# A change to a kernel

A Trainium2 kernel in raw Bass. Each change is traced through the code before it is run; then its result is given, and at the end why.

## The inputs

From the reference program:

~~~python
kernel_name = 'mk_prb_d2_jaxref_r8_92b0a2'
~~~

The reference program's inputs, by name, type and shape:

~~~text
L0_attn_x: float32 [1, 2048, 128]
L0_attn_norm_weight: float32 [128]
L0_attn_Wk: float32 [64, 128]
L0_attn_Wv: float32 [128, 128]
L0_attn_Wq: float32 [64, 128]
L0_attn_eta: float32 [64]
L0_attn_Wout: float32 [128, 128]
L0_ffn_w_gate: float32 [128, 16]
L0_ffn_w_noise: float32 [128, 16]
L0_ffn_W1: float32 [16, 128, 256]
L0_ffn_b1: float32 [16, 256]
L0_ffn_W2: float32 [16, 256, 128]
L0_ffn_b2: float32 [16, 128]
L1_attn_wq: float32 [1, 128, 128]
L1_attn_wk: float32 [1, 128, 128]
L1_attn_wv: float32 [1, 128, 128]
L1_attn_wo: float32 [128, 128]
L1_ffn_w1_w: float32 [512, 128]
L1_ffn_w1_s: float32 [512]
L1_ffn_w2_w: float32 [512, 128]
L1_ffn_w2_s: float32 [512]
L1_ffn_h1_w: float32 [512, 512]
L1_ffn_h1_s: float32 [512]
L1_ffn_h2_w: float32 [512, 512]
L1_ffn_h2_s: float32 [512]
L1_ffn_w3_w: float32 [128, 512]
L1_ffn_w3_s: float32 [128]
~~~

## The kernel

This version passes the check below. Parts that the changes do not touch are left out, as marked.

~~~python
from contextlib import ExitStack
import numpy as np
import concourse.bass as bass
from concourse import mybir
ALU = mybir.AluOpType
ACT = mybir.ActivationFunctionType
AX = mybir.AxisListType
F32 = mybir.dt.float32
I32 = mybir.dt.int32
F16 = mybir.dt.float16
P = 128
T, D = 2048, 128
NT = T // P
F = 64
HALF = 16
S = T // HALF
# ... lines 17 to 19 left out
N = float(F * D)
BANK = 512
EPS_LN, EPS_RMS, ETA_MIN = 1e-5, 1e-6, 1e-6
# ... lines 23 to 29 left out
LOW = 2.0 ** 11
LIMIT = 2.0 ** 15
C_ID, C_CAUSAL, C_ONES, C_END = 0, 128, 256, 384
RW = L + 2
R_N, R_0, R_CD, R_D, R_G, R_T, R_Q, R_B, R_R, R_E, R_X = range(L, L + 11)
# ... lines 35 to 40 stand in the diff
    c[:, C_ID:C_ID + P] = np.eye(P)
    c[:, C_CAUSAL:C_CAUSAL + P] = np.where(i[None, :] > i[:, None], -1e30, 0.0)
    c[:, C_ONES:C_ONES + P] = 1.0
    return c
class Order:
    def __init__(self, engine, semaphore):
        self.engine, self.semaphore, self.n, self.offset = engine, semaphore, 0, 0
    def did(self, instruction):
        instruction.then_inc(self.semaphore, 1)
        self.n += 1
        return self.n
    def need(self, n):
        self.engine.wait_ge(self.semaphore, n + self.offset)
def program(nc, a, out):
    with ExitStack() as ctx:
        def sb(name, shape, dt=F32):
            return ctx.enter_context(nc.sbuf_tensor(name, shape, dt))
        def sem(name):
            return ctx.enter_context(nc.semaphore(name))
        x = sb("x", [P, NT, D])
        xn = sb("xn", [P, NT, D])
        xT = sb("xT", [P, T])
        con = sb("con", [P, C_END])
        ident = con[:, C_ID:C_ID + P]
        ones = con[:, C_ONES:C_ONES + P]
# ... lines 66 to 72 left out
        w2e = sb("w2e", [P, 2, D])
        b1e = sb("b1e", [P, 2])
        b2e = sb("b2e", [P, D])
        st = sb("st", [P, NT, 6])
        mv = sb("mv", [P, NT, 2])
        lnt = sb("lnt", [P, 7, NT])
        mxb = sb("mxb", [P, 40])
        rsums = sb("rsums", [P, 40])
        small = sb("small", [P, 40])
# ... lines 82 to 86 left out
        wturn, wswap, wskip, wvT2, wo, WVO, s3 = (take(P) for _ in range(7))
        w1T, w2T, w3T = (take(HID) for _ in range(3))
        w3T = w3T.rearrange("p (m e) -> p m e", m=HT4)
        s1, s2, sh1, sh2, s1h, s12 = (take(HT4) for _ in range(6))
        a_tab = at[0]
        HT = take(2 * T).rearrange("p (h t) -> p h t", h=2)
        cosT, sinT = arena[:, a_tab:a_tab + T], arena[:, a_tab + T:a_tab + 2 * T]
        a_blocks = at[0]
        KU = take(SH * 2 * L).rearrange("p (c t i) -> p c t i", c=SH, t=2)
        UXf = take(SH * 2 * (HALF + 1))
        UX = UXf.rearrange("p (c h j) -> p c h j", c=SH, h=2)
# ... lines 98 to 104 stand in the diff
        Gf = take((HALF + 1) * S)
        G = Gf.rearrange("p (j s) -> p j s", j=HALF + 1)
        CC = take(6 * (L + 1) * L)[0:W].rearrange("p (q j t) -> p q j t", q=6, j=L + 1)
        GG = take(L * L)[0:W].rearrange("p (j t) -> p j t", j=L)
        VC = take(L * L)[0:W].rearrange("p (j l) -> p j l", j=L)
        tmpA, tmpB = (Gf[0:W, L * L * i:L * L * (i + 1)].rearrange("p (j t) -> p j t", j=L) for i in range(2))
        tmpC, tmpD = (xrT[0:W, L * L * i:L * L * (i + 1)].rearrange("p (j t) -> p j t", j=L) for i in range(2))
# ... lines 112 to 127 left out
        MW = take(D)
# ... lines 129 to 136 left out
        MS, MQ, DIAG = OJf[0:F, 2 * T:2 * T + D], OJf[0:F, 2 * T + D:2 * T + 2 * D], OJf[:, 2 * T + 2 * D:2 * T + 3 * D]
        MT = OJf[:, 2 * T + 3 * D:2 * T + 3 * D + F]
        g_ = OJf[:, 2 * T + 4 * D:2 * T + 4 * D + 16]
        vt, dv_, d2, sp_ = (g_[:, i:i + 1] for i in range(4))
        kt, su, rs, r2, mean, var, sd, rinv_ = (g_[0:F, i:i + 1] for i in range(4, 12))
# ... lines 142 to 171 left out
        s12a, tern, ends = small[:, 0:HT4], small[:, 4:15], small[:, 16:16 + 3 * HT4]
        sums, reach, tmax, top_, ends_ok, fits = small[:, 28:30], small[:, 30:32], small[:, 32:33], small[:, 33:34], small[:, 34:35], small[:, 35:36]
        low_scale = small[:, 36:37]
        mxs, nbs, rsum, rinv = (lnt[:, i, :] for i in range(2, 6))
        PS = ctx.enter_context(nc.psum_tensor("PS", [P, 8, BANK], F32))
        flag = sb("flag", [1, 1], I32)
        fits_flag = sb("fits_flag", [1, 1], I32)
        x_in = [sem(f"x_in{c}") for c in range(4)]
        early_in, eta_in, moe_in, late_in = sem("early_in"), sem("eta_in"), sem("moe_in"), sem("late_in")
        dve_order, dve_order2, act_order, pool_order, loop_order = (
            sem(n) for n in ("dve_order", "dve_order2", "act_order", "pool_order", "loop_order"))
        var_ready, sd_ready = sem("var_ready"), sem("sd_ready")
        xr_ready, xn_ready, set_once = sem("xr_ready"), sem("xn_ready"), sem("set_once")
        xrt_done, xrt_act, xrt_dve = sem("xrt_done"), sem("xrt_act"), sem("xrt_dve")
        k_done, v_done, kphi_act, vt_ready, vx_ready = sem("k_done"), sem("v_done"), sem("kphi_act"), sem("vt_ready"), sem("vx_ready")
# ... lines 187 to 193 stand in the diff
            sem(n) for n in ("vc_ready", "oj_ready", "b_ready", "sb_ready", "rows_set", "outer_ready"))
        ssq_ready, sigma_ready, w_ready, h_ready = sem("ssq_ready"), sem("sigma_ready"), sem("w_ready"), sem("h_ready")
        wts_ready, wcol_done, uw_ready, mw_done, mw_act = (sem(n) for n in ("wts_ready", "wcol_done", "uw_ready", "mw_done", "mw_act"))
        c0_ready, shift_done, agree_ready, count_done, flag_set = (sem(n) for n in ("c0_ready", "shift_done", "agree_ready", "count_done", "flag_set"))
        ao_done, x1_ready = sem("ao_done"), sem("x1_ready")
        token_ready, state_ready, pred_done, d2_ready, ss_done, s_ready = (
            sem(n) for n in ("token_ready", "state_ready", "pred_done", "d2_ready", "ss_done", "s_ready"))
        rows_ready, sum_done, sq_rows_ready, sq_done, var_s_ready, sd_s_ready = (
            sem(n) for n in ("rows_ready", "sum_done", "sq_rows_ready", "sq_done", "var_s_ready", "sd_s_ready"))
        gmt_done, gmt_act, gmw_done, gmw_act = (sem(n) for n in ("gmt_done", "gmt_act", "gmw_done", "gmw_act"))
        tab_in, small_in, h_in = sem("tab_in"), sem("small_in"), [sem(f"h_in{i}") for i in range(2)]
        var2_ready, sd2_ready, shift_ready, xn2_act, xn2_dve, xt2_done, xt2_act = (
            sem(n) for n in ("var2_ready", "sd2_ready", "shift_ready", "xn2_act", "xn2_dve", "xt2_done", "xt2_act"))
        wvo_done, wvo_act, turn_done, skip_done, skip_act, rope_dve, turned_dve, turned_pool = (
            sem(n) for n in ("wvo_done", "wvo_act", "turn_done", "skip_done", "skip_act", "rope_dve", "turned_dve", "turned_pool"))
        v1_done, v1_act = sem("v1_done"), sem("v1_act")
        s_done, bias_ready, p_ready, pt_done, pt_act, pv_done, pv_read = (
            sem(n) for n in ("s_done", "bias_ready", "p_ready", "pt_done", "pt_act", "pv_done", "pv_read"))
        z_done, tanh_ready, hA_ready = sem("z_done"), sem("tanh_ready"), sem("hA_ready")
        g1_done, g1_act, g2_done, g2_act, y_done, out_ready = (
            sem(n) for n in ("g1_done", "g1_act", "g2_done", "g2_act", "y_done", "out_ready"))
        scales_ready = sem("scales_ready")
        w16_ready, xh_act, xl_ready, gate_high, gate_low, wsq_act, wc_ready, tern_ready, rest_ready, low_ready, pool2_order = (
            sem(n) for n in ("w16_ready", "xh_act", "xl_ready", "gate_high", "gate_low", "wsq_act", "wc_ready", "tern_ready", "rest_ready", "low_ready", "pool2_order"))
        sums_ready, sums_done, reach_ready, fits_ready, fits_done, fits_set = (sem(n) for n in ("sums_ready", "sums_done", "reach_ready", "fits_ready", "fits_done", "fits_set"))
        gw_in, gz_done, gt_ready, ga_ready, gh_done, gb_ready, gy_done, gy_read, net_order = (
            sem(n) for n in ("gw_in", "gz_done", "gt_ready", "ga_ready", "gh_done", "gb_ready", "gy_done", "gy_read", "net_order"))
        out_sem, out_again = sem("out_sem"), sem("out_again")
        def bank(b, rows=P, cols=BANK):
            return PS[0:rows, b, 0:cols]
# ... lines 224 to 241 left out
        def _(sp):
# ... lines 243 to 248 left out
            sp.dma_start(w2e[:], a["L0_ffn_W2"][EXPERT].rearrange("(k p) o -> p k o", p=P)).then_inc(moe_in, 16)
# ... lines 250 to 253 left out
            for dst, n in ((wturn, "w_turn"), (wswap, "w_swap"), (wskip, "w_skip"), (wvT2, "wv_T"), (wo, "L1_attn_wo"), (w1T, "w1_T"), (w2T, "w2_T"),
                           (w3T, "w3_T"), (s1, "s1"), (s2, "s2"), (sh1, "sh1"), (sh2, "sh2")):
                sp.dma_start(dst, a[n]).then_inc(small_in, 16)
            sp.dma_start(s3, a["L1_ffn_w3_s"].rearrange("(o d) -> o d", o=1).broadcast_to([P, D])).then_inc(small_in, 16)
            sp.wait_ge(eo_done, 4)
            for i, n in enumerate(("cos", "sin")):
                sp.dma_start((cosT, sinT)[i], a[n]).then_inc(tab_in, 16)
            sp.wait_ge(x1_ready, 4)
# ... lines 262 to 280 left out
        def _(pe):
            mm, tr = nc.tensor.matmul, nc.tensor.transpose
# ... lines 283 to 299 left out
            for ch in range(4):
                mm(bank(ch), wvT[:, :], xrT[:, ch * BANK:(ch + 1) * BANK], start=True, stop=True).then_inc(v_done, 1)
            pe.wait_ge(late_in, 32)
            pe.wait_ge(vt_ready, 2)
            for hf in range(2):
                for b in range(2):
                    ch = 2 * hf + b
# ... lines 307 to 309 left out
            def values_gram(r):
                b, s0, cnt = V_RUNS[r]
                pe.wait_ge(vt_ready, min((s0 + cnt) * HALF // BANK, 3) + 1)
                pe.wait_ge(vx_ready, (s0 + cnt - 1) * HALF // BANK + 1)
# ... lines 314 to 345 left out
            for b, (r0, cnt, behind) in enumerate(LANE_RUNS):
                for r in range(r0, r0 + cnt):
                    j = (HALF if r == 0 else r - 1) if not behind else r - 1 - HALF
                    i = tr(PS[0:W, b, (r - r0) * 3 * L:(r - r0 + 1) * 3 * L], G[0:3 * L, j, behind:behind + W], ident[0:3 * L, 0:3 * L])
                i.then_inc(lanes_done, 1)
            pe.wait_ge(xn_ready, NT)
            for n in range(NT):
                if n % 4 == 0:
                    pe.wait_ge(lanes_act, n // 4 + 1)
                i = tr(PS[:, n // 4, (n % 4) * P:(n % 4 + 1) * P], xn[:, n, :], ident)
                if n % 4 == 3:
                    i.then_inc(xnt_done, 1)
            pe.wait_ge(lanes_act, 8)
            tr(PS[0:L, 7, 0:F], KU[F:P, SH - 2, 1, :], con[F:P, C_ID + F:C_ID + P])
            mm(PS[0:L, 7, F:F + D], VT[:, T - L:T], woutT[:, :], start=True, stop=True)
            mm(PS[0:L, 7, F + D:F + 2 * D], ones[:, 0:L], woutT[:, :], start=True, stop=True).then_inc(last_done, 1)
            pe.wait_ge(mrow_ready, 1)
            mm(PS[0:L, 6, 0:1], lane[:, MM, :], con[0:W, C_ID + W - 1:C_ID + W], start=True, stop=True).then_inc(neg_done, 1)
            pe.wait_ge(moe_in, 64)
            pe.wait_ge(xnt_act, 4)
            pe.wait_ge(last_act, 3)
            pe.wait_ge(neg_act, 1)
# ... lines 368 to 381 stand in the diff
            mm(PS[0:W - 1, 6, 0:HALF], con[0:W, C_ID + 1:C_ID + W], c0, start=True, stop=True).then_inc(shift_done, 1)
            pe.wait_ge(uw_ready, 2)
            pe.wait_ge(wvo_act, 1)
            mm(PS[0:F, 7, 0:D], UW, VW, start=True, stop=False)
            mm(PS[0:F, 7, 0:D], WM, WSUM, start=False, stop=True).then_inc(mw_done, 1)
            pe.wait_ge(agree_ready, 1)
            mm(PS[0:1, 4, 1:2], agree[0:W - 1, :], con[0:W - 1, C_ONES:C_ONES + 1], start=True, stop=True).then_inc(count_done, 1)
            def general():
# ... lines 390 to 415 stand in the diff
                b = 4 * (c % 2)
                pe.wait_ge(xn2_act, 2 * c + 2)
                pe.wait_ge(xn2_dve, 2 * c + 2)
                if c >= 2:
                    pe.wait_ge(xt2_act, c - 1)
                for n in range(4 * c, 4 * c + 4):
                    i = tr(PS[:, b, (n % 4) * P:(n % 4 + 1) * P], xn[:, n, :], ident)
                i.then_inc(xt2_done, 1)
            def projected(c):
                b = 4 * (c % 2)
                xc = xT[:, c * BANK:(c + 1) * BANK]
# ... lines 427 to 430 left out
                mm(bank(b + 2), wturn, xc, start=True, stop=True).then_inc(turn_done, 1)
                mm(bank(b + 3), wswap, xc, start=True, stop=True).then_inc(turn_done, 1)
                mm(bank(b + 1), wskip, xc, start=True, stop=True).then_inc(skip_done, 1)
            def values(c):
                b = (0, 4, 1, 5)[c]
                pe.wait_ge(*((xt2_act, c + 3) if c < 2 else (skip_act, 2 * c + 2)))
# ... lines 437 to 446 stand in the diff
                    normed(c + 2)
            for c in range(4):
                values(c)
            def gated(u):
                m, c = u % HT4, u // HT4
# ... lines 452 to 462 left out
            def scores(t):
# ... lines 464 to 469 left out
                for k, (gi, c, cnt) in enumerate(groups_of(t)):
# ... lines 471 to 476 left out
                    if last:
                        i = mm(PS[:, k, (cnt - 1) * P:cnt * P], ident, con[:, C_CAUSAL:C_CAUSAL + P], start=False, stop=True)
                    i.then_inc(s_done, 1)
            def turn_round(t, gi, c, cnt):
                pe.wait_ge(p_ready, gi + 1)
                if gi >= 2:
                    pe.wait_ge(pt_act, gi - 1)
                for b in range(c, c + cnt):
                    i = tr(PS[:, 4 + gi % 2, (b - c) * P:(b - c + 1) * P], Pr[t % 2][:, b * P:(b + 1) * P], ident)
# ... lines 486 to 493 stand in the diff
                    i.then_inc(pv_done, 1)
            for t in range(NT + 1):
                if t < NT:
                    scores(t)
                groups = groups_of(t - 1) if t else []
                for g in groups[0:2]:
                    turn_round(t - 1, *g)
                if t < NT:
                    if t == 0:
# ... lines 503 to 517 stand in the diff
            for layer, (wH, wL, sH, sL, done, read) in enumerate(((h1H, h1L, hAH, hAL, g1_done, g1_act), (h2H, h2L, hBH, hBL, g2_done, g2_act))):
                for ch in range(4):
                    cols = slice(ch * BANK, (ch + 1) * BANK)
                    if layer:
                        pe.wait_ge(low_ready, 4 * ch + 4)
                    for m in range(HT4):
                        u = 4 * ch + m
                        if u >= 8:
# ... lines 526 to 533 stand in the diff
                        i.then_inc(done, 1)
            for n in range(NT):
                if n % 4 == 0:
                    pe.wait_ge(low_ready, 16 + n + 4)
                    if n == 0:
                        pe.wait_ge(g2_act, 12)
                if n == 12:
                    pe.wait_ge(fits_ready, 1)
                    mm(PS[0:1, 7, 0:1], fits, con[:, C_ONES:C_ONES + 1], start=True, stop=True).then_inc(fits_done, 1)
# ... lines 543 to 548 left out
            def network():
                pe.wait_ge(gw_in, 32)
                pe.wait_ge(out_ready, 4)
                with pe.Fori(0, 4) as c:
                    xc = xT[:, bass.ds(c * BANK, BANK)]
                    for m in range(HT4):
                        mm(bank(m), w1T[:, m * P:(m + 1) * P], xc, start=True, stop=True)
                        mm(bank(4 + m), w2T[:, m * P:(m + 1) * P], xc, start=True, stop=True).then_inc(gz_done, 1)
# ... lines 557 to 570 left out
        def _(act):
            f = nc.scalar.activation
            o = Order(act, act_order)
            act.dma_start(con[:], a["shape_constants"]).then_inc(early_in, 16)
            act.dma_start(wkT[:], a["WkT"]).then_inc(early_in, 16)
            act.dma_start(wvT[:], a["WvT"]).then_inc(early_in, 16)
            for h in range(2):
                act.wait_ge(var_ready, h + 1)
                f(lnt[:, 0:2, 8 * h:8 * h + 8], lnt[:, 0:2, 8 * h:8 * h + 8], ACT.Sqrt).then_inc(sd_ready, 1)
            act.wait_ge(early_in, 16 * 4)
            for b in range(2):
                act.wait_ge(xrt_done, b + 1)
                f(xrT[:, b * BANK:(b + 1) * BANK], bank(b), ACT.Copy, scale=normw[:, 0:1]).then_inc(xrt_act, 1)
# ... lines 584 to 590 left out
            f(QT, zq, ACT.Relu).then_inc(qphi_act, 1)
            n = o.did(f(QE, zq, ACT.Relu, scale=-1.0))
            o.need(n)
            for h, (c0, c1, d0) in enumerate(((0, K2, 0), (K2, SH, K2 - 1))):
# ... lines 595 to 597 left out
                f(KU[:, c0:c1, 1, 0:HALF], KU[:, c0:c1, 0, 0:HALF], ACT.Copy, scale=etac[:, 0:1]).then_inc(ku_act, 1)
                f(KU[:, d0:c1 - 1, 1, HALF:L], KU[:, d0 + 1:c1, 0, 0:HALF], ACT.Copy, scale=etac[:, 0:1]).then_inc(ku_act, 1)
            f(QE, QE, ACT.Exp, scale=-1.0).then_inc(qphi_act, 1)
            def values_gram(r):
                b, s0, cnt = V_RUNS[r]
                act.wait_ge(vgram_done, r + 1)
                f(G[2 * L:3 * L, :, s0:s0 + cnt].rearrange("p j s -> p s j"), PS[0:L, b, 0:cnt * (HALF + 1)].rearrange("p (s j) -> p s j", s=cnt),
                  ACT.Copy).then_inc(vgram_act, 1)
# ... lines 606 to 622 left out
            for b, (r0, cnt, behind) in enumerate(LANE_RUNS):
                act.wait_ge(lanes_done, b + 1)
                src = PS[0:W, b, 0:cnt * 3 * L].rearrange("p (j q t) -> p q j t", q=3, t=L)
                if behind:
                    i = f(CC[:, 0:3, r0:r0 + cnt, HALF:L], src[:, :, :, 0:HALF], ACT.Copy)
                else:
                    i = f(CC[:, 0:3, r0:r0 + cnt, :], src, ACT.Copy)
                i.then_inc(lanes_act, 1)
            act.wait_ge(q_ready, 1)
            for ch in range(4):
                act.wait_ge(xnt_done, ch + 1)
                f(xT[:, ch * BANK:(ch + 1) * BANK], bank(ch), ACT.Copy).then_inc(xnt_act, 1)
            act.wait_ge(last_done, 1)
            f(U32, PS[0:L, 7, 0:F], ACT.Copy).then_inc(last_act, 1)
            f(VW, PS[0:L, 7, F:F + D], ACT.Copy).then_inc(last_act, 1)
            f(WSUM, PS[0:L, 7, F + D:F + 2 * D], ACT.Copy).then_inc(last_act, 1)
            act.wait_ge(neg_done, 1)
            f(negm, PS[0:L, 6, 0:1], ACT.Copy, scale=-1.0).then_inc(neg_act, 1)
            act.wait_ge(moe_in, 64)
            for h in range(2):
                for ch in range(4):
                    act.wait_ge(eh_done, 4 * h + ch + 1)
                    f(HT[:, h, ch * BANK:(ch + 1) * BANK], bank((4, 0)[h] + ch), ACT.Relu, bias=b1e[:, h:h + 1]).then_inc(eh_act, 1)
            act.wait_ge(b_ready, 1)
# ... lines 647 to 656 stand in the diff
                act.wait_ge(w_ready, j + 1)
                f(HG[:, j + 1, 1:3], WS[:, j, SCAN - 1:SCAN].broadcast_to([W, 2]), ACT.Sqrt).then_inc(h_ready, 1)
            act.wait_ge(wvo_done, 1)
            f(WVO, PS[:, 7, 0:D], ACT.Copy).then_inc(wvo_act, 1)
            act.wait_ge(mw_done, 1)
            for h0 in (0, F):
                f(MW[h0:h0 + F, :], PS[0:F, 7, 0:D], ACT.Copy).then_inc(mw_act, 1)
# ... lines 664 to 692 stand in the diff
                if c < 3:
                    transposed(c + 1)
                b = 4 * (c % 2)
                cols = slice(c * BANK, (c + 1) * BANK)
                act.wait_ge(skip_done, c + 1)
                f(qT1[0:ROT, cols], PS[0:ROT, b + 1, :], ACT.Copy).then_inc(skip_act, 1)
                f(kT1[0:ROT, cols], PS[ROT:P, b + 1, :], ACT.Copy).then_inc(skip_act, 1)
                act.wait_ge(xt2_act, c + 1)
                high(c)
            for c in range(4):
                act.wait_ge(v1_done, c + 1)
                f(V1[:, 4 * c:4 * c + 4, :].rearrange("p n d -> p (n d)"), bank((0, 4, 1, 5)[c]), ACT.Copy).then_inc(v1_act, 1)
            def tanh(u):
# ... lines 706 to 710 left out
                f(TH[u % 3], PS[:, GATE_BANK[u], 0:ZC], ACT.Tanh, scale=s1h[:, u % HT4:u % HT4 + 1]).then_inc(tanh_ready, 1)
            def weights(i):
# ... lines 713 to 722 left out
                if i >= 2:
# ... lines 724 to 726 left out
                    f(wH, w, ACT.Copy).then_inc(w16_ready, 1)
                    f(wL, w, ACT.Copy, scale=1.0 / LOW).then_inc(w16_ready, 1)
            def turned_back(t):
                for gi, c, cnt in groups_of(t):
                    act.wait_ge(pt_done, gi + 1)
                    f(PT[t % 2][:, c * P:(c + cnt) * P], PS[:, 4 + gi % 2, 0:cnt * P], ACT.Copy).then_inc(pt_act, 1)
# ... lines 733 to 752 left out
            for layer, (s_, done, read) in enumerate(((sh1, g1_done, g1_act), (sh2, g2_done, g2_act))):
                for u in range(4 * HT4):
# ... lines 755 to 760 left out
                    f(high, bank(u % 8), ACT.Gelu, scale=s_[:, u % HT4:u % HT4 + 1]).then_inc(read, 1)
            def network():
                with act.Fori(0, 4) as c:
                    for m in range(HT4):
                        act.wait_ge(gz_done, c * HT4 + m + 1)
                        f(gT[:, m, :], bank(m), ACT.Tanh, scale=s1h[:, m:m + 1]).then_inc(gt_ready, 1)
                    for i, (b0, dst, s_) in enumerate(((0, gB, sh1), (4, gC, sh2))):
                        for m in range(HT4):
                            act.wait_ge(gh_done, c * 2 * HT4 + i * HT4 + m + 1)
                            f(dst[:, m, :], bank(b0 + m), ACT.Gelu, scale=s_[:, m:m + 1]).then_inc(gb_ready, 1)
            network_general_path(act, network)
        @block.gpsimd
        def _(pool):
            tt = nc.gpsimd.tensor_tensor
# ... lines 775 to 783 left out
            nc.gpsimd.memset(EC[:, 0:1], 1.0 + EPS_LN).then_inc(set_once, 1)
            nc.gpsimd.memset(EC[:, 1:2], -EPS_LN).then_inc(set_once, 1)
            pool.wait_ge(set_once, 14)
            nc.gpsimd.memset(SG[:, :, SCAN - 1:SCAN], 1.0).then_inc(set_once, 1)
            nc.gpsimd.memset(ST[:, R_E, 0:1], EPS_LN).then_inc(set_once, 1)
            nc.gpsimd.memset(ST[:, R_X, 1:2], -EPS_LN).then_inc(set_once, 1)
            for ch in range(4):
                pool.wait_ge(vt_ready, ch + 1)
                nc.gpsimd.tensor_copy(VX[:, 32 * ch:32 * ch + 32, 0:HALF], VT[:, ch * BANK:(ch + 1) * BANK].rearrange("p (s i) -> p s i", i=HALF)).then_inc(vx_ready, 1)
            pool.wait_ge(qphi_act, 2)
            tt(QT, QT, QE, ALU.add).then_inc(q_ready, 1)
            pool.wait_ge(rows_set, 3)
            for dst, a_, b_ in ((tmpC, M2, KD), (tmpD, MR, FD)):
                for js, ts in BLOCKS:
                    x_, y_ = lane[:, a_, js], lane[:, b_, ts]
                    sh = [W, js.stop - js.start, ts.stop - ts.start]
                    tt(dst[:, js, ts], x_.unsqueeze(2).broadcast_to(sh), y_.unsqueeze(1).broadcast_to(sh), ALU.mult).then_inc(outer_ready, 1)
            pool.wait_ge(vc_ready, 2)
            for j in range(L - 2):
                n = L - 2 - j
                tt(OJ[j], CC[:, 0, j + 1, j + 2:L].unsqueeze(1).broadcast_to([W, n, n]), VC[:, j, j + 1:L - 1].unsqueeze(2).broadcast_to([W, n, n]),
                   ALU.mult).then_inc(oj_ready, 1)
# ... lines 806 to 814 stand in the diff
            def low_part(low, value, high, rest, cols):
                o2.need(o2.did(tt(rest, value, high, ALU.subtract)))
                return tt(low, rest, low_scale.broadcast_to([P, cols]), ALU.mult)
            o2.need(o2.did(nc.gpsimd.memset(low_scale, LOW)))
            pool.wait_ge(small_in, 16 * 13)
            pool.wait_ge(x1_ready, 4)
# ... lines 821 to 823 left out
            for c in range(4):
                cols = slice(c * BANK, (c + 1) * BANK)
                pool.wait_ge(rope_dve, 2 * c + 2)
                (pool.wait_ge(xl_ready, c) if c else pool.wait_ge(w16_ready, 4))
                tt(kT1[ROT:P, cols], TURN[c % 2][ROT:P, 0, :], TURN[c % 2][ROT:P, 1, :], ALU.add).then_inc(turned_pool, 1)
                pool.wait_ge(xh_act, c + 1)
                pool.wait_ge(turned_pool, c + 1)
                low_part(xL[:, cols], xT[:, cols], xH[:, cols], xd, BANK).then_inc(xl_ready, 1)
            def gate_parts(u):
                m, c = u % HT4, u // HT4
                cols = slice(c * ZC, (c + 1) * ZC)
# ... lines 835 to 838 left out
            def weights(i):
                pool.wait_ge(wsq_act, i + 1)
                o2.need(o2.did(tt(WC[i % 4], WC[i % 4], weights_of(i), ALU.mult)))
                tt(WC[i % 4], WC[i % 4], weights_of(i), ALU.subtract).then_inc(wc_ready, 1)
# ... lines 843 to 857 left out
        def _(dve):
            v = nc.vector
            o = Order(dve, dve_order)
            did, need = o.did, o.need
# ... lines 862 to 864 left out
            def statistics(h):
                for n in range(8 * h, 8 * h + 8):
                    if n % 4 == 0:
                        dve.wait_ge(x_in[n // 4], 16)
                    did(v.bn_stats(st[:, n, :], x[:, n, :]))
                last()
                for n in range(8 * h, 8 * h + 8):
                    did(v.bn_aggr(mv[:, n, :], st[:, n, :]))
                last()
                did(v.tensor_scalar(lnt[:, 0, 8 * h:8 * h + 8], mv[:, 8 * h:8 * h + 8, 1], EPS_LN, None, ALU.add))
                v.tensor_scalar(lnt[:, 1, 8 * h:8 * h + 8], mv[:, 8 * h:8 * h + 8, 1], 1.0 + EPS_RMS, EPS_RMS * EPS_LN, ALU.mult, ALU.add).then_inc(var_ready, 1)
            def rms_normed(h):
# ... lines 877 to 879 left out
                for n in range(8 * h, 8 * h + 8):
                    v.tensor_scalar(XR[:, n, :], x[:, n, :], mv[:, n, 0:1], lnt[:, 1, n:n + 1], ALU.subtract, ALU.mult).then_inc(xr_ready, 1)
# ... lines 882 to 890 left out
            for b in range(2, 4):
                dve.wait_ge(xrt_done, b + 1)
                v.tensor_scalar(xrT[:, b * BANK:(b + 1) * BANK], bank(b), normw[:, 0:1], None, ALU.mult).then_inc(xrt_dve, 1)
# ... lines 894 to 899 left out
            def values(ch):
                dve.wait_ge(v_done, ch + 1)
                v.tensor_copy(VT[:, ch * BANK:(ch + 1) * BANK], bank(ch)).then_inc(vt_ready, 1)
            def keys(h):
# ... lines 904 to 906 left out
                v.scalar_tensor_tensor(out=KU[:, c0:c1, 0, 0:HALF], in0=z, scalar=0.0, in1=KE[:, c0 * HALF:c1 * HALF].rearrange("p (c i) -> p c i", i=HALF),
                                       op0=ALU.max, op1=ALU.add).then_inc(k_ready, 1)
                dve.wait_ge(k_ready, h + 1)
                v.tensor_copy(KU[:, d0:c1 - 1, 0, HALF:L], KU[:, d0 + 1:c1, 0, 0:HALF]).then_inc(ku_ready, 1)
                for hf in range(2):
                    h0 = slice(F * hf, F * hf + F)
                    v.tensor_scalar(UX[h0, c0:c1, hf, 0:HALF], KU[h0, c0:c1, 0, 0:HALF], etac[h0, 0:1], None, ALU.mult).then_inc(ku_ready, 1)
# ... lines 914 to 1001 left out
            for j in range(L):
# ... lines 1003 to 1006 left out
                v.tensor_tensor_scan(WS[:, j, :], SG[:, j, :], ST[:, R_N:R_X + 1, j], 0.0, ALU.mult, ALU.add).then_inc(w_ready, 1)
# ... lines 1008 to 1017 left out
                dve.wait_ge(w_ready, j + 1)
# ... lines 1019 to 1051 left out
            v.tensor_scalar(WM, con[0:L, C_ONES:C_ONES + F], wcol, negm, ALU.mult, ALU.mult).then_inc(uw_ready, 1)
            need(cc)
            dve.wait_ge(shift_done, 1)
            did(v.tensor_tensor(c1[0:W - 1, HALF:L], c1[0:W - 1, HALF:L], PS[0:W - 1, 6, 0:HALF], ALU.subtract))
            last()
            did(v.tensor_reduce(bound, c1, AX.X, ALU.add, apply_absolute_value=True))
# ... lines 1058 to 1061 left out
            def general():
                lo = Order(dve, loop_order)
                lo.did(v.tensor_copy(KF[:, 0:T // 2].rearrange("p (c i) -> p c i", i=HALF), KU[0:F, 0:S // 2, 0, 0:HALF]))
                lo.did(v.tensor_copy(KF[:, T // 2:T].rearrange("p (c i) -> p c i", i=HALF), KU[F:P, 1:SH, 0, 0:HALF]))
                v.memset(MS, 0.0).then_inc(state_ready, 1)
                lo.need(lo.n)
                n0 = lo.n
                per = 8
                with dve.Fori(0, T) as t:
                    lo.offset = t * per
                    dve.wait_ge(state_ready, t + 1)
                    lo.did(v.tensor_copy(vt, VT[:, bass.ds(t, 1)]))
                    n = lo.did(v.tensor_copy(kt, KF[:, bass.ds(t, 1)]))
# ... lines 1075 to 1097 stand in the diff
                    v.tensor_scalar(MS, MS, rinv_, None, ALU.mult).then_inc(state_ready, 1)
                    assert lo.n == n0 + per
                dve.wait_ge(state_ready, T + 1)
            general_path(dve, general)
# ... lines 1102 to 1133 stand in the diff
                cols = slice(c * BANK, (c + 1) * BANK)
                if c >= 2:
                    dve.wait_ge(turned_pool, c - 1)
                    dve.wait_ge(turned_dve, c - 1)
                dve.wait_ge(turn_done, 2 * c + 1)
                v.tensor_tensor(TURN[c % 2][:, 0, :], bank(b + 2), cosT[:, cols], ALU.mult).then_inc(rope_dve, 1)
                dve.wait_ge(turn_done, 2 * c + 2)
                v.tensor_tensor(TURN[c % 2][:, 1, :], bank(b + 3), sinT[:, cols], ALU.mult).then_inc(rope_dve, 1)
                if c < 2:
                    normed(c + 2)
                dve.wait_ge(rope_dve, 2 * c + 2)
                v.tensor_tensor(qT1[ROT:P, cols], TURN[c % 2][0:ROT, 0, :], TURN[c % 2][0:ROT, 1, :], ALU.add).then_inc(turned_dve, 1)
            def gate(u):
# ... lines 1147 to 1152 left out
                need(did(v.scalar_tensor_tensor(out=ZG, in0=TH[u % 3], scalar=1.0, in1=PS[:, GATE_BANK[u], 0:ZC], op0=ALU.add, op1=ALU.mult)))
# ... lines 1154 to 1157 left out
            for t in range(NT + 1):
                if t < NT:
                    groups = groups_of(t)
                    for k, (gi, c, cnt) in enumerate(groups):
                        dve.wait_ge(s_done, gi + 1)
                        i = did(v.tensor_reduce(mxb[:, gi:gi + 1], PS[:, k, 0:cnt * P], AX.X, ALU.max))
                    need(i)
                    g0, g1 = groups[0][0], groups[-1][0]
                    top = mxb[:, g0:g1 + 1]
                    if g1 > g0:
# ... lines 1168 to 1184 stand in the diff
                    total = rsums[:, g0:g0 + 1]
                    if g1 > g0:
                        total = rsum[:, t - 1:t]
                        need(did(v.tensor_reduce(total, rsums[:, g0:g1 + 1], AX.X, ALU.add)))
                    need(did(v.reciprocal(rinv[:, t - 1:t], total)))
                    dve.wait_ge(pv_done, t)
                    v.scalar_tensor_tensor(out=x[:, t - 1, :], in0=PS[:, 7, ((t - 1) % 4) * D:((t - 1) % 4 + 1) * D], scalar=rinv[:, t - 1:t],
                                           in1=x[:, t - 1, :], op0=ALU.mult, op1=ALU.add).then_inc(pv_read, 1)
                i = t - 5
                if 0 <= i < 11:
                    dve.wait_ge(wc_ready, i + 1)
                    v.tensor_reduce(tern[:, i:i + 1], WC[i % 4], AX.X, ALU.max, apply_absolute_value=True).then_inc(tern_ready, 1)
            dve.wait_ge(reach_ready, 2)
            did(v.tensor_scalar(ends[:, 0:HT4], s12a, float(D * D), None, ALU.mult))
            did(v.tensor_scalar(ends[:, HT4:2 * HT4], sh1, reach[:, 0:1], None, ALU.mult))
            i = did(v.tensor_scalar(ends[:, 2 * HT4:3 * HT4], sh2, reach[:, 1:2], None, ALU.mult))
            need(i)
            need(did(v.tensor_reduce(top_, ends, AX.X, ALU.max, apply_absolute_value=True)))
# ... lines 1203 to 1206 left out
            for piece in range(2 * 4 * HT4):
                ch, m = piece // HT4 % 4, piece % HT4
# ... lines 1209 to 1212 left out
                v.tensor_tensor(RP[m], FP[m], high, ALU.subtract).then_inc(rest_ready, 1)
                dve.wait_ge(rest_ready, piece + 1)
                v.tensor_scalar((hBL, hAL)[piece // (4 * HT4)][:, m, ch * BANK:(ch + 1) * BANK], RP[m], LOW, None, ALU.mult).then_inc(low_ready, 1)
            for b in range(4):
# ... lines 1217 to 1223 left out
                xb = x[:, 4 * b:4 * b + 4, :].rearrange("p n d -> p (n d)")
                v.tensor_tensor(fin[:, 4 * b:4 * b + 4, :].rearrange("p n d -> p (n d)"), xb, w, ALU.add).then_inc(out_ready, 1)
            def network():
                xf, ff = x[:, :, :].rearrange("p n d -> p (n d)"), fin[:, :, :].rearrange("p n d -> p (n d)")
                dve.wait_ge(out_sem, 64)
                with dve.Fori(0, 4) as c:
                    for m in range(HT4):
                        dve.wait_ge(gt_ready, c * HT4 + m + 1)
                        v.scalar_tensor_tensor(out=gz[:, m, :], in0=gT[:, m, :], scalar=1.0, in1=bank(m), op0=ALU.add, op1=ALU.mult).then_inc(net_order, 1)
# ... lines 1233 to 1239 left out
                    v.tensor_tensor(ff[:, bass.ds(c * BANK, BANK)], xf[:, bass.ds(c * BANK, BANK)], ysc[:, 0:BANK], ALU.add).then_inc(gy_read, 1)
# ... lines 1241 to 1271 left out
~~~

## The check

Each version is built for the chip and then run in the instruction-level simulator with its race detector on. The run must end, and the outputs must be finite and agree with the reference within bounds. A version can fail by a data race, a semaphore race, a deadlock, NaN or inf, wrong values, a read of memory that it has not written, or a refusal by the build. The simulator fills memory that was never written with NaN and refuses most reads of bytes that still belong to an earlier tile. The race detector takes semaphore waits and drains, with what follows from them, as order. Queue order serves between TensorE's matmuls and transposes, except in the row-tile case below; on another engine it does not order a compute instruction's write after an earlier compute instruction's read, whatever the distance. It also counts as data races, when nothing orders them, two engines on one PSUM bank and 32-partition quadrant, reads included; two matmuls from different row tiles of one tiling mode into one bank and quadrant; and two Pool instructions in which different Q7 cores both read or both write the same 16 partitions, the cores being counted from each operand's start partition. A wait on an engine's compute instruction covers its earlier compute instructions. Most reads of SBUF or PSUM bytes last written under another tensor's name are refused, padding included.

## Change 1, to the kernel above

~~~diff
--- before.py
+++ after.py
@@ -35,6 +35,7 @@
 R_Z = R_R + (R_R - R_D)
 R_END = R_Z + 1
 SCAN = R_X - R_N + 1
+EO_STEP = 25
 def shape_constants():
     c = np.zeros((P, C_END), np.float32)
     i = np.arange(P)
@@ -98,7 +99,6 @@
         VT = take(T + HALF)
         VX = take(S * (HALF + 1)).rearrange("p (s j) -> p s j", s=S)
         xrT = take(T)
-        MOE = xrT
         KE = take(SH * HALF)
         QT, QE = take(T // 2), xT[:, 0:T // 2]
         XR = arena[:, at[0]:at[0] + T].rearrange("p (n d) -> p n d", n=NT)
@@ -187,7 +187,7 @@
         eta_set, k_ready, ku_ready, ku_act = sem("eta_set"), sem("k_ready"), sem("ku_ready"), sem("ku_act")
         vgram_done, vgram_act, gram_done, gram_act, gram_dve, lanes_done, lanes_act = (
             sem(n) for n in ("vgram_done", "vgram_act", "gram_done", "gram_act", "gram_dve", "lanes_done", "lanes_act"))
-        xnt_done, xnt_act, eh_done, eh_act, eo_done, eo_act = (sem(n) for n in ("xnt_done", "xnt_act", "eh_done", "eh_act", "eo_done", "eo_act"))
+        xnt_done, xnt_act, eh_done, eh_act, eo_done = (sem(n) for n in ("xnt_done", "xnt_act", "eh_done", "eh_act", "eo_done"))
         q_done, qphi_act, q_ready, xres_ready = sem("q_done"), sem("qphi_act"), sem("q_ready"), sem("xres_ready")
         last_done, last_act, mrow_ready, neg_done, neg_act = (sem(n) for n in ("last_done", "last_act", "mrow_ready", "neg_done", "neg_act"))
         vc_ready, oj_ready, b_ready, sb_ready, rows_set, outer_ready = (
@@ -368,14 +368,15 @@
             for h in range(2):
                 for ch in range(4):
                     mm(bank((4, 0)[h] + ch), w1e[:, h * P:(h + 1) * P], xT[:, ch * BANK:(ch + 1) * BANK], start=True, stop=True).then_inc(eh_done, 1)
+            pe.wait_ge(small_in, 16 * 13)
             pe.wait_ge(eh_act, 8)
+            mm(PS[:, 7, 0:D], wvT2, wo, start=True, stop=True).then_inc(wvo_done, 1)
+            pe.wait_ge(w_ready, EO_STEP)
             for n in range(NT):
                 for h in range(2):
-                    i = mm(PS[:, n // 4, (n % 4) * P:(n % 4 + 1) * P], HT[:, h, n * P:(n + 1) * P], w2e[:, h, :], start=(h == 0), stop=(h == 1))
+                    i = mm(PS[:, n // 4, (n % 4) * P:(n % 4 + 1) * P], HT[:, h, n * P:(n + 1) * P], w2e[:, h, :], start=(h == 0 and n % 4 == 0), stop=False)
                 if n % 4 == 3:
                     i.then_inc(eo_done, 1)
-            pe.wait_ge(small_in, 16 * 13)
-            mm(PS[:, 7, 0:D], wvT2, wo, start=True, stop=True).then_inc(wvo_done, 1)
             pe.wait_ge(wts_ready, 1)
             mm(PS[0:L, 5, 0:1], wts, con[0:W, C_ID + W - 1:C_ID + W], start=True, stop=True).then_inc(wcol_done, 1)
             pe.wait_ge(c0_ready, 1)
@@ -390,26 +391,25 @@
                 with pe.Fori(0, T) as t:
                     pe.wait_ge(state_ready, t + 1)
                     pe.wait_ge(token_ready, t + 1)
-                    mm(PS[:, 0, 0:1], MS, kt, start=True, stop=True)
-                    mm(PS[:, 1, 0:D], ones, DIAG, start=True, stop=True).then_inc(pred_done, 1)
+                    mm(PS[:, 4, 0:1], MS, kt, start=True, stop=True)
+                    mm(PS[:, 5, 0:D], ones, DIAG, start=True, stop=True).then_inc(pred_done, 1)
                     pe.wait_ge(d2_ready, t + 1)
-                    mm(PS[:, 2, 0:1], ones, d2, start=True, stop=True).then_inc(ss_done, 1)
+                    mm(PS[:, 6, 0:1], ones, d2, start=True, stop=True).then_inc(ss_done, 1)
                     pe.wait_ge(rows_ready, t + 1)
-                    mm(PS[:, 3, 0:1], ones[0:F, :], rs, start=True, stop=True).then_inc(sum_done, 1)
+                    mm(PS[:, 7, 0:1], ones[0:F, :], rs, start=True, stop=True).then_inc(sum_done, 1)
                     pe.wait_ge(sq_rows_ready, t + 1)
-                    mm(PS[:, 3, 1:2], ones[0:F, :], r2, start=True, stop=True).then_inc(sq_done, 1)
+                    mm(PS[:, 7, 1:2], ones[0:F, :], r2, start=True, stop=True).then_inc(sq_done, 1)
                 pe.wait_ge(state_ready, T + 1)
-                tr(PS[:, 0, 0:F], MS, con[0:F, C_ID:C_ID + F]).then_inc(gmt_done, 1)
+                tr(PS[:, 4, 0:F], MS, con[0:F, C_ID:C_ID + F]).then_inc(gmt_done, 1)
                 pe.wait_ge(gmt_act, 1)
                 mm(PS[0:F, 7, 0:D], MT, woutT[:, :], start=True, stop=True).then_inc(gmw_done, 1)
                 pe.wait_ge(gmw_act, 2)
             pe.wait_ge(mw_act, 2)
             general_path(pe, general)
             pe.wait_ge(q_ready, 1)
-            pe.wait_ge(eo_act, 4)
             for n in range(NT):
                 h0 = F * (n // (NT // 2))
-                i = mm(PS[:, 4 + n // 4, (n % 4) * P:(n % 4 + 1) * P], QT[h0:h0 + F, n % (NT // 2) * P:(n % (NT // 2) + 1) * P], MW[h0:h0 + F, :], start=True, stop=True)
+                i = mm(PS[:, n // 4, (n % 4) * P:(n % 4 + 1) * P], QT[h0:h0 + F, n % (NT // 2) * P:(n % (NT // 2) + 1) * P], MW[h0:h0 + F, :], start=False, stop=(n % 4 == 3))
                 if n % 4 == 3:
                     i.then_inc(ao_done, 1)
             def normed(c):
@@ -437,10 +437,10 @@
                 for n in range(4 * c, 4 * c + 4):
                     i = mm(PS[:, b, (n % 4) * P:(n % 4 + 1) * P], xT[:, n * P:(n + 1) * P], WVO, start=True, stop=True)
                 i.then_inc(v1_done, 1)
-            pe.wait_ge(x1_ready, 4)
-            pe.wait_ge(wvo_act, 1)
+            pe.wait_ge(x1_ready, 1)
             normed(0)
             normed(1)
+            pe.wait_ge(x1_ready, 4)
             for c in range(4):
                 projected(c)
                 if c < 2:
@@ -486,8 +486,8 @@
                 i.then_inc(pt_done, 1)
             def weighted(t, gi, c, cnt):
                 pe.wait_ge(pt_act, gi + 1)
-                if c == 0 and t:
-                    pe.wait_ge(pv_read, t)
+                if c == 0:
+                    (pe.wait_ge(pv_read, t) if t else pe.wait_ge(reach_ready, 2))
                 for b in range(c, c + cnt):
                     i = mm(PS[:, 7, (t % 4) * D:(t % 4 + 1) * D], PT[t % 2][:, b * P:(b + 1) * P], V1[:, b, :], start=(b == 0), stop=(b == t))
                 if c + cnt > t:
@@ -503,15 +503,14 @@
                         pe.wait_ge(skip_act, 8)
                         pe.wait_ge(rope_dve, 8)
                         pe.wait_ge(v1_act, 4)
+                        pe.wait_ge(sums_ready, 2)
+                        mm(PS[:, 7, 0:2], ones, sums, start=True, stop=True).then_inc(sums_done, 1)
                 for u in GATE_TILE[t]:
                     gated(u)
                 for k, g in enumerate(groups):
                     weighted(t - 1, *g)
                     if k + 2 < len(groups):
                         turn_round(t - 1, *groups[k + 2])
-                if t == NT - 2:
-                    pe.wait_ge(sums_ready, 2)
-                    mm(PS[:, 6, 0:2], ones, sums, start=True, stop=True).then_inc(sums_done, 1)
             pe.wait_ge(w16_ready, 2 * 11)
             pe.wait_ge(gate_low, NU)
             pe.wait_ge(pv_read, NT)
@@ -526,8 +525,6 @@
                             pe.wait_ge(read, u - 7)
                         elif layer:
                             pe.wait_ge(g1_act, 8 + u + 1)
-                        elif u == 6:
-                            pe.wait_ge(reach_ready, 2)
                         for k in range(HT4):
                             mm(bank(u % 8), wH[:, k, m * P:(m + 1) * P], sH[:, k, cols], start=(k == 0), stop=False)
                             i = mm(bank(u % 8), wL[:, k, m * P:(m + 1) * P], sL[:, k, cols], start=False, stop=(k == HT4 - 1))
@@ -647,10 +644,6 @@
             f(lane[:, SB, :], lane[:, T0, :], ACT.Sqrt).then_inc(sb_ready, 1)
             act.wait_ge(set_once, 17)
             for j in range(L):
-                if 20 <= j < 24:
-                    ch = j - 20
-                    act.wait_ge(eo_done, ch + 1)
-                    f(MOE[:, ch * BANK:(ch + 1) * BANK], bank(ch), ACT.Copy).then_inc(eo_act, 1)
                 act.wait_ge(ssq_ready, j + 1)
                 f(SG[:, j, 2:11].rearrange("p (g k) -> p g k", k=3)[:, :, 0:2], SQ[:, j:j + 1].unsqueeze(2).broadcast_to([W, 3, 2]),
                   ACT.Sqrt).then_inc(sigma_ready, 1)
@@ -664,29 +657,35 @@
             def general():
                 with act.Fori(0, T) as t:
                     act.wait_ge(ss_done, t + 1)
-                    f(sp_, PS[:, 2, 0:1], ACT.Sqrt).then_inc(s_ready, 1)
+                    f(sp_, PS[:, 6, 0:1], ACT.Sqrt).then_inc(s_ready, 1)
                     act.wait_ge(var_s_ready, t + 1)
                     f(sd, var, ACT.Sqrt).then_inc(sd_s_ready, 1)
                 act.wait_ge(gmt_done, 1)
-                f(MT, PS[:, 0, 0:F], ACT.Copy).then_inc(gmt_act, 1)
+                f(MT, PS[:, 4, 0:F], ACT.Copy).then_inc(gmt_act, 1)
                 act.wait_ge(gmw_done, 1)
                 for h0 in (0, F):
                     f(MW[h0:h0 + F, :], PS[0:F, 7, 0:D], ACT.Copy).then_inc(gmw_act, 1)
             general_path(act, general)
-            act.wait_ge(var2_ready, 1)
-            f(lnt[:, 1, :], lnt[:, 0, :], ACT.Sqrt).then_inc(sd2_ready, 1)
+            def deviations(h):
+                half = slice(8 * h, 8 * h + 8)
+                act.wait_ge(var2_ready, h + 1)
+                f(lnt[:, 1, half], lnt[:, 0, half], ACT.Sqrt).then_inc(sd2_ready, 1)
             def normed(c):
                 for n in range(4 * c, 4 * c + 2):
                     f(xn[:, n, :], x[:, n, :], ACT.Identity, scale=lnt[:, 1, n:n + 1], bias=lnt[:, 6, n:n + 1]).then_inc(xn2_act, 1)
-            act.wait_ge(shift_ready, 1)
             def transposed(c):
                 act.wait_ge(xt2_done, c + 1)
                 f(xT[:, c * BANK:(c + 1) * BANK], bank(4 * (c % 2)), ACT.Copy).then_inc(xt2_act, 1)
             def high(c):
                 f(xH[:, c * BANK:(c + 1) * BANK], xT[:, c * BANK:(c + 1) * BANK], ACT.Copy).then_inc(xh_act, 1)
+            deviations(0)
+            act.wait_ge(shift_ready, 1)
             normed(0)
             normed(1)
             transposed(0)
+            deviations(1)
+            act.wait_ge(shift_ready, 2)
+            f(small[:, 38:39], lnt[:, 1, 8:9], ACT.Tanh)
             for c in range(4):
                 if c < 2:
                     normed(c + 2)
@@ -806,9 +805,6 @@
             xf, xnf = x[:, :, :].rearrange("p n d -> p (n d)"), xn[:, :, :].rearrange("p n d -> p (n d)")
             pool.wait_ge(xn_ready, NT)
             n = o.did(tt(xf, xf, xnf, ALU.add))
-            pool.wait_ge(eo_act, 4)
-            o.need(n)
-            n = o.did(tt(xf, xf, MOE, ALU.add))
             o.need(n)
             tt(x[:, :, :], x[:, :, :], b2e[:, :].unsqueeze(1).broadcast_to([P, NT, D]), ALU.add).then_inc(xres_ready, 1)
             o2 = Order(pool, pool2_order)
@@ -1075,23 +1071,23 @@
                     lo.need(n)
                     v.tensor_scalar(DIAG, ident, vt, None, ALU.mult).then_inc(token_ready, 1)
                     dve.wait_ge(pred_done, t + 1)
-                    n = lo.did(v.tensor_tensor(dv_, vt, PS[:, 0, 0:1], ALU.subtract))
+                    n = lo.did(v.tensor_tensor(dv_, vt, PS[:, 4, 0:1], ALU.subtract))
                     lo.need(n)
                     v.tensor_tensor(d2, dv_, dv_, ALU.mult).then_inc(d2_ready, 1)
                     dve.wait_ge(s_ready, t + 1)
                     n = lo.did(v.scalar_tensor_tensor(out=su, in0=kt, scalar=sp_[0:F, :], in1=etac[0:F, :], op0=ALU.mult, op1=ALU.mult))
                     lo.need(n)
-                    n = lo.did(v.scalar_tensor_tensor(out=MS, in0=PS[0:F, 1, 0:D], scalar=su, in1=MS, op0=ALU.mult, op1=ALU.add))
+                    n = lo.did(v.scalar_tensor_tensor(out=MS, in0=PS[0:F, 5, 0:D], scalar=su, in1=MS, op0=ALU.mult, op1=ALU.add))
                     lo.need(n)
                     v.tensor_reduce(rs, MS, AX.X, ALU.add).then_inc(rows_ready, 1)
                     dve.wait_ge(sum_done, t + 1)
-                    n = lo.did(v.tensor_scalar(mean, PS[0:F, 3, 0:1], 1.0 / N, None, ALU.mult))
+                    n = lo.did(v.tensor_scalar(mean, PS[0:F, 7, 0:1], 1.0 / N, None, ALU.mult))
                     lo.need(n)
                     n = lo.did(v.tensor_scalar(MS, MS, mean, None, ALU.subtract))
                     lo.need(n)
                     v.tensor_tensor_reduce(out=MQ, in0=MS, in1=MS, scale=1.0, scalar=0.0, op0=ALU.mult, op1=ALU.add, accum_out=r2).then_inc(sq_rows_ready, 1)
                     dve.wait_ge(sq_done, t + 1)
-                    v.tensor_scalar(var, PS[0:F, 3, 1:2], 1.0 / N, EPS_LN, ALU.mult, ALU.add).then_inc(var_s_ready, 1)
+                    v.tensor_scalar(var, PS[0:F, 7, 1:2], 1.0 / N, EPS_LN, ALU.mult, ALU.add).then_inc(var_s_ready, 1)
                     dve.wait_ge(sd_s_ready, t + 1)
                     n = lo.did(v.reciprocal(rinv_, sd))
                     lo.need(n)
@@ -1102,32 +1098,48 @@
             o2 = Order(dve, dve_order2)
             did, need = o2.did, o2.need
             dve.wait_ge(xres_ready, 1)
-            for b in range(4):
+            def first_block(b):
                 xb = x[:, 4 * b:4 * b + 4, :].rearrange("p n d -> p (n d)")
                 dve.wait_ge(ao_done, b + 1)
-                v.tensor_tensor(xb, xb, bank(4 + b), ALU.add).then_inc(x1_ready, 1)
-                if b:
-                    for n in range(4 * b - 4, 4 * b):
-                        i = did(v.bn_aggr(mv[:, n, :], st[:, n, :]))
+                v.tensor_tensor(xb, xb, bank(b), ALU.add).then_inc(x1_ready, 1)
+            def statistics(b):
                 dve.wait_ge(x1_ready, b + 1)
                 for n in range(4 * b, 4 * b + 4):
-                    i = did(v.bn_stats(st[:, n, :], x[:, n, :]))
-                need(i)
-            for n in range(12, NT):
-                i = did(v.bn_aggr(mv[:, n, :], st[:, n, :]))
-            need(i)
-            v.tensor_scalar(lnt[:, 0, :], mv[:, :, 1], EPS_LN, None, ALU.add).then_inc(var2_ready, 1)
+                    did(v.bn_stats(st[:, n, :], x[:, n, :]))
+            def variances(h):
+                need(o2.n)
+                for n in range(8 * h, 8 * h + 8):
+                    did(v.bn_aggr(mv[:, n, :], st[:, n, :]))
+                need(o2.n)
+                v.tensor_scalar(lnt[:, 0, 8 * h:8 * h + 8], mv[:, 8 * h:8 * h + 8, 1], EPS_LN, None, ALU.add).then_inc(var2_ready, 1)
+            def shifts(h):
+                half = slice(8 * h, 8 * h + 8)
+                dve.wait_ge(sd2_ready, h + 1)
+                need(did(v.reciprocal(lnt[:, 1, half], lnt[:, 1, half])))
+                v.scalar_tensor_tensor(out=lnt[:, 6, half], in0=mv[:, half, 0], scalar=-1.0, in1=lnt[:, 1, half], op0=ALU.mult, op1=ALU.mult).then_inc(shift_ready, 1)
+            def normed(c):
+                for n in range(4 * c + 2, 4 * c + 4):
+                    v.tensor_scalar(xn[:, n, :], x[:, n, :], mv[:, n, 0:1], lnt[:, 1, n:n + 1], ALU.subtract, ALU.mult).then_inc(xn2_dve, 1)
+            first_block(0)
+            statistics(0)
+            first_block(1)
+            statistics(1)
+            variances(0)
+            first_block(2)
+            shifts(0)
+            normed(0)
+            statistics(2)
+            first_block(3)
+            statistics(3)
+            variances(1)
+            normed(1)
+            shifts(1)
             dve.wait_ge(small_in, 16 * 13)
             v.tensor_scalar(s1h, s1, 0.5, None, ALU.mult).then_inc(scales_ready, 1)
             v.scalar_tensor_tensor(out=s12, in0=s1, scalar=0.5, in1=s2, op0=ALU.mult, op1=ALU.mult).then_inc(scales_ready, 1)
-            dve.wait_ge(sd2_ready, 1)
-            need(did(v.reciprocal(lnt[:, 1, :], lnt[:, 1, :])))
-            v.scalar_tensor_tensor(out=lnt[:, 6, :], in0=mv[:, :, 0], scalar=-1.0, in1=lnt[:, 1, :], op0=ALU.mult, op1=ALU.mult).then_inc(shift_ready, 1)
-            def normed(c):
-                for n in range(4 * c + 2, 4 * c + 4):
-                    v.tensor_scalar(xn[:, n, :], x[:, n, :], mv[:, n, 0:1], lnt[:, 1, n:n + 1], ALU.subtract, ALU.mult).then_inc(xn2_dve, 1)
-            normed(0)
-            normed(1)
+            need(did(v.tensor_tensor(s12a, s1, s2, ALU.mult)))
+            v.tensor_reduce(sums[:, 0:1], s12a, AX.X, ALU.add, apply_absolute_value=True).then_inc(sums_ready, 1)
+            v.tensor_reduce(sums[:, 1:2], sh1, AX.X, ALU.add, apply_absolute_value=True).then_inc(sums_ready, 1)
             dve.wait_ge(tab_in, 32)
             for c in range(4):
                 b = 4 * (c % 2)
@@ -1168,17 +1180,13 @@
                         need(did(v.tensor_reduce(mxs[:, t:t + 1], top, AX.X, ALU.max)))
                         top = mxs[:, t:t + 1]
                     v.tensor_scalar(nbs[:, t:t + 1], top, -1.0 / D, None, ALU.mult).then_inc(bias_ready, 1)
+                if t == 0:
+                    dve.wait_ge(sums_done, 1)
+                    v.tensor_scalar(reach[:, 0:1], PS[:, 7, 0:1], float(D * D), None, ALU.mult).then_inc(reach_ready, 1)
+                    dve.wait_ge(reach_ready, 1)
+                    v.tensor_tensor(reach[:, 1:2], reach[:, 0:1], PS[:, 7, 1:2], ALU.mult).then_inc(reach_ready, 1)
                 for u in GATE_TILE[t]:
                     gate(u)
-                if t == NT - 3:
-                    need(did(v.tensor_tensor(s12a, s1, s2, ALU.mult)))
-                    v.tensor_reduce(sums[:, 0:1], s12a, AX.X, ALU.add, apply_absolute_value=True).then_inc(sums_ready, 1)
-                    v.tensor_reduce(sums[:, 1:2], sh1, AX.X, ALU.add, apply_absolute_value=True).then_inc(sums_ready, 1)
-                if t == NT - 1:
-                    dve.wait_ge(sums_done, 1)
-                    v.tensor_scalar(reach[:, 0:1], PS[:, 6, 0:1], float(D * D), None, ALU.mult).then_inc(reach_ready, 1)
-                    dve.wait_ge(reach_ready, 1)
-                    v.tensor_tensor(reach[:, 1:2], reach[:, 0:1], PS[:, 6, 1:2], ALU.mult).then_inc(reach_ready, 1)
                 if t:
                     g0, g1 = groups_of(t - 1)[0][0], groups_of(t - 1)[-1][0]
                     dve.wait_ge(p_ready, g1 + 1)
~~~

### Trace

1. The diff, in order.
- `EO_STEP = 25` is a new constant.
- `MOE = xrT` and the `eo_act` semaphore go.
- PE: the `wvo` matmul (bank 7) moves ahead of the expert output matmuls (banks 0-3). Those wait for `w_ready` 25 and stay open (`stop=False`).
- PE `general`: banks 0-3 become 4-7.
- PE attention output: banks 4-7 become 0-3, with `start=False`; the `eo_act` wait goes.
- PE: `x1_ready` is split 1/4; the second `wvo_act` wait goes.
- PE: the `sums` matmul moves from bank 6 at t=14 to bank 7 at t=0. `weighted` waits on `reach_ready`, and the u==6 wait goes.
- ACT: the MOE copies go, `general` banks shift, `deviations` works by halves, and a Tanh writes `small[:, 38:39]`.
- Pool: the MOE add goes with its wait.
- DVE: `general` banks shift, LayerNorm works by halves, and `sums`/`reach` move early.

2. Does the open accumulation keep the right numbers? For n=0, h=0, `start` is true: M is 128, so bank 0's bits clear in all quadrants. n=0, h=1 adds in columns 0:128. n=1, h=0 has `start` false and clear bits in 128:256, so it overwrites; h=1 adds. n=15 ends bank 3 likewise. Afterwards `mm(PS[:, n // 4, ...], QT..., MW..., start=False, ...)` meets set bits in every column and adds. The Trainium skill's PSUM page says that a matmul without the first flag adds where the bit is set and overwrites where it is clear, and that `last_mm` has no effect on hardware. The missing per-column `stop` therefore loses nothing.

3. Does anything touch banks 0-3 in between? The printed PE work there is `wts` in bank 5, `c0` in bank 6, UW/VW in bank 7, `agree` in bank 4. `general` now uses 4, 5, 6, 7, and its ACT and DVE reads moved with it: `sp_` reads 6, MT reads 4, `dv_` 4, MS 5, mean and var 7. No printed line disturbs the open sums.

4. Different row heights: expert matmuls have K=128, attention ones K=64 at rows 0 or 64. Is queue order enough into bank 0? PE waits `mw_act` 2, ACT's copy waited `mw_done`, and that matmul was issued after the expert ones. The wait covers them, so order is by semaphore. Within the attention set, banks 0-1 take rows 0-63 and banks 2-3 rows 64-127; no bank mixes row tiles.

5. Bank 7 for `wvo`: `eh_act` 8 frees all banks of the hidden layer. ACT copies WVO under `wvo_done`, and `UW, VW` waits `wvo_act` 1 before overwriting bank 7. The removed later wait is already implied on PE.

6. Can `w_ready` 25 hang? KU's `HALF:L` is filled from 16 columns, so L=32 and the scan posts 32 increments. ACT's loop used to wait on `eo_done`; that is gone, so steps 1 to 25 no longer need PE's expert output. PE waits `small_in` 208 before that; SP starts those loads ahead of its own `eo_done` wait. SP's lines 250-253 are left out. `cosT`, which aliases HT, loads after `eo_done` 4, so HT is not overwritten early by it.

7. Pool drops `pool.wait_ge(eo_act, 4)`. That wait also carried `moe_in` 64, through PE and ACT. The remaining final add reads `b2e`. Who orders its load? The DMA line for `b2e` is left out; `moe_in` 64 fits w1e, w2e, b1e, b2e. Pool still waits `rows_set` 3, `vc_ready` 2 and `xn_ready` 16. ACT waits `moe_in` 64 before `eh_act`, `b_ready` and `sb_ready`; if DVE sets the rows after `sb_ready`, `rows_set` 3 carries the load. The semaphores are declared `b_ready`, `sb_ready`, `rows_set`, `outer_ready`, which fits that chain, but lines 914-1001 decide it and are left out. This stays open as the chief risk. The two Pool adds on x keep `o.need(n)`.

8. DVE blocks. `first_block(0)` waits `ao_done` 1 and reads bank 0, posting `x1_ready` 1. Statistics 0 and 1 give 8 counts, `need(8)`, then 8 aggregates, `need(16)`, then `var2_ready` 1. ACT's `deviations(0)` posts `sd2_ready` 1; `shifts(0)` takes the reciprocal, waits for it, and posts `shift_ready` 1. The second half repeats with value 2. `normed(1)` before `shifts(1)` uses columns 4:8, all half 0. ACT's normed(0) and normed(1) use columns 0-1 and 4-5 after `shift_ready` 1; `normed(2)` follows `shift_ready` 2. No column is read early.

9. ACT posts `sd2_ready` 2 after `transposed(0)`, which needs `xt2_done` 1. PE's `normed(0)` needs `xn2_act` 2 and `xn2_dve` 2; DVE posts the latter in `normed(0)`, before it waits `sd2_ready` 2. PE needs only `x1_ready` 1 there. No cycle. PE's bank 0 transpose comes after DVE's bank 0 read; the `normed(1)` transpose in bank 4 follows the flag work and DVE's posts; `projected(0)` on banks 1-3 follows `x1_ready` 4.

10. The Tanh reads `lnt[:, 1, 8:9]` after `shift_ready` 2, which follows the waited reciprocal. Column 38 of `small` lies beyond `low_scale` at 36, and no printed view covers it.

11. `sums`: DVE waits `small_in` 208, computes `s12a`, needs it, and posts twice. PE at t=0 waits `rope_dve` 8, which frees bank 7 from `projected(3)`, then `sums_ready` 2. DVE finishes t=0 maxima, waits `sums_done`, reads bank 7, and posts `reach_ready` 1 then 2. PE's first `weighted(0, ...)` comes at t=1 and waits 2. Before the matmul PE needs only scores and earlier copies, so no ring forms. The removed u==6 wait protected bank 6, which sums no longer uses; bank 7 is covered by `pv_read` 16. GATE_BANK is left out, but bank 7 belongs to the weighted values throughout.

12. Forecast: the accumulation, bank moves and halves close on printed lines. The riskiest access is Pool's read of `b2e`, closed if `rows_set` follows `sb_ready`, whose ACT producer follows `act.wait_ge(moe_in, 64)`. If nothing orders it, a data race would come first. The printed order favours a pass.

Verdict before the run: it passes the check (chance of passing: 64 in 100).

### Result

The version passed the check.

## Why change 1 passed

A near version failed with a data race:

~~~text
PsumBankConflict: PSUM bank conflict (core 0): Activation READ(PS) and the earlier PE WRITE(PS) both use PSUM bank 7, partitions 0-31, and nothing orders them: the earlier instruction is PE instruction #285 and engine Activation is only synchronized with PE instructions through #280.
Prior Instruction I-449 :  PE Matmult wait:S[small_in]>=208 out=[dt.float32@PS_set+3584:[[4096, 128], [1, 128]]] in=[dt.float32@arena_set+512:[[45000, 128], [1, 128]], dt.float32@arena_set+384:[[45000, 128], [1, 128]]] start_tensor_calc=True stop_tensor_calc=True tile_size=(128, 128) tile_position=(0, 0)  update:S[wvo_done]++1
[cut]
~~~

From that version to this one:

~~~diff
--- before.py
+++ after.py
@@ -370,4 +370,5 @@
                     mm(bank((4, 0)[h] + ch), w1e[:, h * P:(h + 1) * P], xT[:, ch * BANK:(ch + 1) * BANK], start=True, stop=True).then_inc(eh_done, 1)
             pe.wait_ge(small_in, 16 * 13)
+            pe.wait_ge(eh_act, 8)
             mm(PS[:, 7, 0:D], wvT2, wo, start=True, stop=True).then_inc(wvo_done, 1)
             pe.wait_ge(w_ready, EO_STEP)
@@ -409,5 +410,5 @@
             for n in range(NT):
                 h0 = F * (n // (NT // 2))
-                i = mm(PS[:, n // 4, (n % 4) * P:(n % 4 + 1) * P], QT[h0:h0 + F, n % (NT // 2) * P:(n % (NT // 2) + 1) * P], MW[h0:h0 + F, :], start=False, stop=True)
+                i = mm(PS[:, n // 4, (n % 4) * P:(n % 4 + 1) * P], QT[h0:h0 + F, n % (NT // 2) * P:(n % (NT // 2) + 1) * P], MW[h0:h0 + F, :], start=False, stop=(n % 4 == 3))
                 if n % 4 == 3:
                     i.then_inc(ao_done, 1)
~~~

The easiest place to break was bank 7 when the `wvo` matmul moved ahead of the expert output matmuls. The hidden layer writes `bank((4, 0)[h] + ch)`, so its fourth matmul (h=0, ch=3) also uses bank 7, and ACT reads that bank in its `Relu` under `eh_done` 4. What keeps the move right is `pe.wait_ge(eh_act, 8)` ahead of `mm(PS[:, 7, 0:D], wvT2, wo, ...)`: all eight ACT reads are then done.

The near version lacks that wait there; `small_in` says only that loads landed. Its message names PE instruction #285, the matmul that increments `wvo_done`, against an Activation read of bank 7, partitions 0-31, with ACT synchronized through #280. With #285 directly behind the eight hidden matmuls, the fourth is #280, so the read is likely that `Relu`.

The kernel before change 1 had `eh_act` 8 before its expert matmuls, and `wvo` came after them. The rule is the check's, two engines on one PSUM bank and quadrant, and the Trainium skill's PSUM page states the same as a hardware error.

The open accumulation also holds: one `start` per bank, at `n % 4 == 0`, with the `start=False` expert matmuls behind it, leaves set bits in all columns, so the `start=False` attention matmuls add. The simulator pass settles nothing about the chip.

The trace in hindsight. The forecast was right. Step 5 decided it: `eh_act` 8 frees bank 7 before `wvo`, which is the line the near version lacks. Step 2 closed the shared sums correctly.

Step 8 has one false detail: "`normed(1)` before `shifts(1)` uses columns 4:8". The DVE loop `range(4 * c + 2, 4 * c + 4)` gives 6 and 7 for c=1; both lie in half 0, so its conclusion stands.

Step 7 rested on left-out lines, the `b2e` load and the setting of `rows_set`; the pass shows that its order holds in this version, not by which lines. Step 11's "bank 7 belongs to the weighted values throughout" is too strong: the `sums` matmul itself writes bank 7 at t=0, and GATE_BANK is not printed, so the printed lines do not show that no gate uses that bank.

To carry over. When a matmul into a PSUM bank is moved ahead of other work, check that every other engine's last access to that bank and quadrant, read or write, is still ordered before it; a wait on its input loads does not by itself free the bank.
